# Expert-loop load and scatter semaphores shared by block pairs, routed-sum buffer folded into the result buffer, and final additions rescheduled

A Trainium2 kernel in raw Bass, reviewed for correctness before it was run.

## The reference

~~~python
import numpy as np
import jax
import jax.numpy as jnp
def _softmax(x, axis=-1):
    return jax.nn.softmax(x, axis=axis)
def _gelu(x):
    return jax.nn.gelu(x, approximate=True)
def _silu(x):
    return jax.nn.silu(x)
def _sigmoid(x):
    return jax.nn.sigmoid(x)
def _layernorm(x, axis=-1, eps=1e-05):
    m = jnp.mean(x, axis=axis, keepdims=True)
    v = jnp.var(x, axis=axis, keepdims=True)
    return (x - m) / jnp.sqrt(v + eps)
def _scatter_add(tgt, idx, src, axis=0):
    return tgt.at[idx].add(src)
def _segment_sum(src, seg, n):
    return jax.ops.segment_sum(src, seg, n)
kernel_name = 'mk_seq_preln_d1_jaxref_r8_9956cf'
def setup_inputs(seed: int=0):
    np.random.seed(seed)
    _w = jnp.asarray
    def _L0_attn_setup():
        import jax, jax.numpy as jnp
        import numpy as np
        NUM_HEADS = 16
        EPS = 1e-06
        def _split_heads(t, h):
            b, s, d = t.shape
            return t.reshape(b, s, h, d // h).transpose(0, 2, 1, 3)
        key = jax.random.key(seed)
        ks = jax.random.split(key, 6)
        b, s, d = (4, 512, 128)
        scale = 1.0 / np.sqrt(d)
        return {'x': jax.random.normal(ks[0], (b, s, d), dtype=jnp.float32), 'wq': jax.random.normal(ks[1], (d, d), dtype=jnp.float32) * scale, 'wk': jax.random.normal(ks[2], (d, d), dtype=jnp.float32) * scale, 'wv': jax.random.normal(ks[3], (d, d), dtype=jnp.float32) * scale, 'wo': jax.random.normal(ks[4], (d, d), dtype=jnp.float32) * scale, 'bo': jnp.zeros((d,), dtype=jnp.float32)}
    _L0_attn_in = _L0_attn_setup()
    def _L0_ffn_setup():
        import jax, jax.numpy as jnp
        import numpy as np
        D_MODEL = 128
        N_EXPERTS = 16
        TOP_K = 2
        EXPERT_DIM = 128
        SHARED_DIM = 256
        B, T = (2, 128)
        key = jax.random.key(seed)
        ks = jax.random.split(key, 7)
        std = 0.02
        return {'x': jax.random.normal(ks[0], (B, T, D_MODEL), dtype=jnp.float32), 'router_w': jax.random.normal(ks[1], (N_EXPERTS, D_MODEL), dtype=jnp.float32) * std, 'gate_up_w': jax.random.normal(ks[2], (N_EXPERTS, D_MODEL, 2 * EXPERT_DIM), dtype=jnp.float32) * std, 'down_w': jax.random.normal(ks[3], (N_EXPERTS, EXPERT_DIM, D_MODEL), dtype=jnp.float32) * std, 'shared_gate_w': jax.random.normal(ks[4], (SHARED_DIM, D_MODEL), dtype=jnp.float32) * std, 'shared_up_w': jax.random.normal(ks[5], (SHARED_DIM, D_MODEL), dtype=jnp.float32) * std, 'shared_down_w': jax.random.normal(ks[6], (D_MODEL, SHARED_DIM), dtype=jnp.float32) * std}
    _L0_ffn_in = _L0_ffn_setup()
    _d = {'L0_attn_x': _L0_attn_in['x'], 'L0_attn_wq': _L0_attn_in['wq'], 'L0_attn_wk': _L0_attn_in['wk'], 'L0_attn_wv': _L0_attn_in['wv'], 'L0_attn_wo': _L0_attn_in['wo'], 'L0_attn_bo': _L0_attn_in['bo'], 'L0_ffn_router_w': _L0_ffn_in['router_w'], 'L0_ffn_gate_up_w': _L0_ffn_in['gate_up_w'], 'L0_ffn_down_w': _L0_ffn_in['down_w'], 'L0_ffn_shared_gate_w': _L0_ffn_in['shared_gate_w'], 'L0_ffn_shared_up_w': _L0_ffn_in['shared_up_w'], 'L0_ffn_shared_down_w': _L0_ffn_in['shared_down_w']}
    _x0 = _d['L0_attn_x']
    _d['L0_attn_x'] = jax.random.normal(jax.random.fold_in(jax.random.key(seed), 1), (16, 256, 128), dtype=_x0.dtype)
    del _x0
    return _d
def reference(L0_attn_x, L0_attn_wq, L0_attn_wk, L0_attn_wv, L0_attn_wo, L0_attn_bo, L0_ffn_router_w, L0_ffn_gate_up_w, L0_ffn_down_w, L0_ffn_shared_gate_w, L0_ffn_shared_up_w, L0_ffn_shared_down_w):
    def _L0_attn_ref(x, wq, wk, wv, wo, bo):
        import jax, jax.numpy as jnp
        import numpy as np
        NUM_HEADS = 16
        EPS = 1e-06
        def _split_heads(t, h):
            b, s, d = t.shape
            return t.reshape(b, s, h, d // h).transpose(0, 2, 1, 3)
        h = NUM_HEADS
        q = _split_heads(x @ wq.T, h)
        k = _split_heads(x @ wk.T, h)
        v = _split_heads(x @ wv.T, h)
        qf = jax.nn.elu(q) + 1.0
        kf = jax.nn.elu(k) + 1.0
        k_sum = jnp.sum(kf, axis=-2)
        denom = jnp.sum(qf * k_sum[:, :, None, :], axis=-1, keepdims=True) + EPS
        kv = jnp.einsum('bhsd,bhse->bhde', kf, v)
        q_kv = jnp.einsum('bhsd,bhde->bhse', qf, kv)
        out = q_kv / denom
        b, _, s, dh = out.shape
        out = out.transpose(0, 2, 1, 3).reshape(b, s, h * dh)
        return out @ wo.T + bo
    def _L0_ffn_ref(x, router_w, gate_up_w, down_w, shared_gate_w, shared_up_w, shared_down_w):
        import jax, jax.numpy as jnp
        import numpy as np
        D_MODEL = 128
        N_EXPERTS = 16
        TOP_K = 2
        EXPERT_DIM = 128
        SHARED_DIM = 256
        B, T = (2, 128)
        Bb, Tt, C = x.shape
        N = Bb * Tt
        E = gate_up_w.shape[0]
        logits = jnp.einsum('btc,ec->bte', x, router_w)
        top_vals, top_idx = jax.lax.top_k(logits, TOP_K)
        gates = jax.nn.sigmoid(top_vals)
        xf = x.reshape(N, C)
        sel = top_idx.reshape(N, TOP_K)
        gw = gates.reshape(N, TOP_K)
        w_full = jnp.zeros((N, E), dtype=x.dtype).at[jnp.arange(N)[:, None], sel].add(gw)
        gu = jnp.einsum('nc,ech->neh', xf, gate_up_w)
        gate, up = jnp.split(gu, 2, axis=-1)
        h = jax.nn.silu(gate) * up
        out_all = jnp.einsum('neh,ehc->nec', h, down_w)
        moe = jnp.einsum('ne,nec->nc', w_full, out_all).reshape(Bb, Tt, C)
        sg = jnp.einsum('btc,sc->bts', x, shared_gate_w)
        su = jnp.einsum('btc,sc->bts', x, shared_up_w)
        shared = jnp.einsum('bts,cs->btc', jax.nn.silu(sg) * su, shared_down_w)
        return moe + shared
    x = L0_attn_x
    x = x + _L0_attn_ref(_layernorm(x, axis=-1), L0_attn_wq, L0_attn_wk, L0_attn_wv, L0_attn_wo, L0_attn_bo)
    x = x + _L0_ffn_ref(_layernorm(x, axis=-1), L0_ffn_router_w, L0_ffn_gate_up_w, L0_ffn_down_w, L0_ffn_shared_gate_w, L0_ffn_shared_up_w, L0_ffn_shared_down_w)
    return x
_drawn_inputs = setup_inputs
def setup_inputs(seed=0):
    import zlib
    import numpy as np
    out = dict(_drawn_inputs(seed))
    spreads = {'L0_attn_bo': (0.0, 0.1)}
    factors = {'L0_attn_wq': 3.425,
     'L0_ffn_router_w': 8.0,
     'L0_ffn_gate_up_w': 8.0,
     'L0_ffn_down_w': 8.0,
     'L0_ffn_shared_gate_w': 6.899,
     'L0_ffn_shared_up_w': 6.837,
     'L0_ffn_shared_down_w': 6.81}
    for name, (base, spread) in spreads.items():
        noise = np.random.default_rng([zlib.crc32(name.encode()), seed]).standard_normal(out[name].shape)
        drawn = base * np.exp(spread * noise) if base else spread * noise
        out[name] = jnp.asarray(drawn.astype(out[name].dtype))
    for name, factor in factors.items():
        out[name] = (out[name] * factor).astype(out[name].dtype)
    return out
~~~

## The kernel before

This version passed the check below.

Parts that the change does not touch are left out, as marked.

~~~python
import concourse.bass as bass
from concourse import mybir
from contextlib import ExitStack
P = 128
D = 128
HEADS = 16
HD = D // HEADS
BATCHES, SEQ = 16, 256
TOKENS = BATCHES * SEQ
EXPERTS, TOP_K = 16, 2
EXP_DIM = 128
SHARED = 256
LN_EPS, ATT_EPS = 1e-5, 1e-6
QUAD = 4
QTOK = QUAD * P
NQ = TOKENS // QTOK
SPQ = QTOK // SEQ
RK = D + HEADS
REGION = TOKENS + P
REGION_BLOCKS = REGION // P
ROW = D + 2
SKIP = 1 << 20
PAIRS = TOP_K * TOKENS
MAX_BLOCKS = PAIRS // P + EXPERTS - 1
BODY = 16
TURNS = -(-MAX_BLOCKS // BODY)
BLOCKS = TURNS * BODY
HALF = 2 * P
HALVES = TOKENS // HALF
AHEAD = 5
AFTER = AHEAD + TURNS - 1
ACT_PADS = 6
LATER = 2
LEAD = 4
C_IDENT, C_TRI, C_MASK = 0, P, 2 * P
C_IOTA = C_MASK + RK
C_BASE = C_IOTA + EXPERTS
C_SLOT = C_BASE + EXPERTS
C_CUM = C_SLOT + 1
C_ALL = C_CUM + 2 * EXPERTS
W_Q, W_KV, W_O, W_R = 0, D, 3 * D, 4 * D
W_ALL = 4 * D + EXPERTS
F_EXP = 2 * EXP_DIM + D
F_SG = EXPERTS * F_EXP
F_SU = F_SG + SHARED
F_SD = F_SU + SHARED
F_ALL = F_SD + SHARED // P * D
def preln_block(nc, x, w_att, bo, w_ffn, consts, tokid, out):
    F32, BF16 = mybir.dt.float32, mybir.dt.bfloat16
    U32, I32 = mybir.dt.uint32, mybir.dt.int32
    ALU, ACT, AX = mybir.AluOpType, mybir.ActivationFunctionType, mybir.AxisListType
    x_v = x.rearrange("(q b p j) c -> q p b (j c)", b=SPQ, p=P, j=2)
    out_v = out.rearrange("(q b p j) c -> q p b (j c)", b=SPQ, p=P, j=2)
    with ExitStack() as ctx:
        def sb(name, shape, dt=F32):
            return ctx.enter_context(nc.sbuf_tensor(name, shape, dt))
        def pb(name, shape):
            return ctx.enter_context(nc.psum_tensor(name, shape, F32))
        def sem(name):
            return ctx.enter_context(nc.semaphore(name))
        routed = nc.dram_tensor("routed", ((EXPERTS + 1) * REGION, ROW), F32, kind="Internal").ap()
        results = nc.dram_tensor("results", (PAIRS, D), F32, kind="Internal").ap()
        res_v = results.rearrange("(k q b p j) c -> k q p b (j c)", k=TOP_K, b=SPQ, p=P, j=2)
        X = sb("X", [P, NQ * QTOK])
        X1 = sb("X1", [P, NQ * QTOK])
        ZT = sb("ZT", [P, NQ * QTOK])
        WA = sb("WA", [P, W_ALL])
        WF = sb("WF", [P, F_ALL])
        CN = sb("CN", [P, C_ALL])
        TOK = sb("TOK", [P, NQ * QUAD * TOP_K], U32)
# ... lines 71 to 76 left out
        ident = CN[:, C_IDENT:C_IDENT + P]
        a_stat = sb("a_stat", [P, NQ * QUAD, 6])
        a_mv = sb("a_mv", [P, NQ * QUAD, 2])
        a_rs = sb("a_rs", [P, 6, NQ * QUAD])
        XN = sb("XN", [P, 2, QUAD, D])
        XNT = sb("XNT", [P, 2, QTOK])
        rq = sb("rq", [P, QTOK])
        eq = sb("eq", [P, QTOK])
        rk = sb("rk", [P, QUAD, D])
        ek = sb("ek", [P, QUAD, D])
        QF = sb("QF", [P, 2, QTOK])
        KF = sb("KF", [P, 2, QUAD, D])
        V = sb("V", [P, 2, QUAD, D + 4])
        KV = sb("KV", [P, SPQ, RK])
        den = sb("den", [P, QUAD, HEADS])
        rden = sb("rden", [P, QUAD, HEADS])
        att = sb("att", [P, QUAD, D])
        attT = sb("attT", [P, QTOK])
        c_stat = sb("c_stat", [P, QUAD, 6])
        c_mv = sb("c_mv", [P, QUAD, 2])
        c_rs = sb("c_rs", [P, 6, QUAD])
        Z = sb("Z", [P, 2, QUAD, TOP_K, ROW])
        zT = sb("zT", [P, QTOK])
        top = sb("top", [P, QUAD, 8])
        top_i = sb("top_i", [P, QUAD, 8], U32)
# ... lines 102 to 107 left out
        ROWS = sb("ROWS", [P, 2, QUAD, TOP_K], U32)
        gate_e = sb("gate_e", [P, QUAD, TOP_K])
        gate_1 = sb("gate_1", [P, QUAD, TOP_K])
        pad = sb("pad", [P, ROW])
        pad_at = sb("pad_at", [1, EXPERTS], I32)
        nb_a = sb("nb_a", [EXPERTS, P], I32)
        nb_b = sb("nb_b", [EXPERTS, P], I32)
        nb = sb("nb", [EXPERTS, P])
        before = sb("before", [P, EXPERTS])
        before_nb = sb("before_nb", [P, EXPERTS])
        blk = sb("blk", [P, 8])
        table_f = sb("table_f", [P, 2])
        table_b = sb("table_b", [1, LEAD + P], I32)
        table_e = sb("table_e", [1, LEAD + P], I32)
        XS = sb("XS", [P, BODY, ROW])
        Y = sb("Y", [P, BODY, D])
        xhT = sb("xhT", [P, 2, 2, P])
        sg = sb("sg", [P, 2, EXP_DIM])
        h = sb("h", [P, 2, EXP_DIM])
        sh_s = sb("sh_s", [P, 2 * HALF])
        sh_h = sb("sh_h", [P, 2 * HALF])
        YL = sb("YL", [P, NQ, TOP_K, QTOK])
        ysum = sb("ysum", [P, 2, QTOK])
        pT = pb("pT", [P, 512])
        pQ = pb("pQ", [P, 512])
        pKVN = pb("pKVN", [P, QUAD, 256])
        pKV = pb("pKV", [P, 2, 256])
        pN = pb("pN", [P, QUAD, 256])
        pZ = pb("pZ", [P, 512])
        pO = pN[:, 0:2, :].rearrange("p a c -> p (a c)")
        pAT = pKV[:, :, :].rearrange("p a c -> p (a c)")
        pL = pZ[:, 0:QUAD * EXPERTS].rearrange("p (t e) -> p t e", e=EXPERTS)
        pR = pZ[:, 128:128 + QUAD * EXPERTS].rearrange("p (t e) -> p t e", e=EXPERTS)
        pXH = pT[:, 0:2 * P].rearrange("p (a c) -> p a c", a=2)
        pGU = [pQ, pZ]
        pY = pKVN[:, 0, 0:D]
        pSG = [pKVN[:, 2:4, :].rearrange("p a c -> p (a c)"), pQ]
        pSU = [pN[:, 0:2, :].rearrange("p a c -> p (a c)"), pN[:, 2:4, :].rearrange("p a c -> p (a c)")]
        pSD = pAT[:, 0:2 * D]
        s_cn, s_tok, s_wa, s_wf = sem("s_cn"), sem("s_tok"), sem("s_wa"), sem("s_wf")
        waited = sem("waited")
        s_x = sem("s_x")
        s_ones, s_tri, s_bo, s_bo_all = sem("s_ones"), sem("s_tri"), sem("s_bo"), sem("s_bo_all")
        s_xb = sem("s_xb")
        a_stats, a_aggr, a_rstd, a_norm = sem("a_stats"), sem("a_aggr"), sem("a_rstd"), sem("a_norm")
        a_ln, a_y, a_n1, a_n2 = sem("a_ln"), sem("a_y"), sem("a_n1"), sem("a_n2")
        a_shift = sem("a_shift")
        c_ln, c_y, c_n1, c_n2 = sem("c_ln"), sem("c_y"), sem("c_n1"), sem("c_n2")
        a_T, a_xT, a_q, a_kv = sem("a_T"), sem("a_xT"), sem("a_q"), sem("a_kv")
        a_rk, a_ek, a_rq, a_eq, a_v = sem("a_rk"), sem("a_ek"), sem("a_rq"), sem("a_eq"), sem("a_v")
        a_kf, a_qf = sem("a_kf"), sem("a_qf")
        b_kv, b_mask1, b_mask, b_num = sem("b_kv"), sem("b_mask1"), sem("b_mask"), sem("b_num")
        b_den, b_rden, b_att = sem("b_den"), sem("b_rden"), sem("b_att")
        b_T, b_aT, b_wo = sem("b_T"), sem("b_aT"), sem("b_wo")
        c_x1, c_stats, c_aggr, c_rstd = sem("c_x1"), sem("c_stats"), sem("c_aggr"), sem("c_rstd")
        c_z, c_zdup, c_T, c_zT, c_zT2 = sem("c_z"), sem("c_zdup"), sem("c_T"), sem("c_zT"), sem("c_zT2")
        c_lg, c_top, c_idx = sem("c_lg"), sem("c_top"), sem("c_idx")
        c_oh, c_ch, c_rank, c_chq, c_cha = sem("c_oh"), sem("c_ch"), sem("c_rank"), sem("c_chq"), sem("c_cha")
        c_slot, c_slotk, c_rows = sem("c_slot"), sem("c_slotk"), sem("c_rows")
        c_ge, c_g1, c_pay = sem("c_ge"), sem("c_g1"), sem("c_pay")
        scat = [sem("scat0"), sem("scat1")]
        t_cnt, t_nba, t_nbb, t_nb, t_cum = sem("t_cnt"), sem("t_nba"), sem("t_nbb"), sem("t_nb"), sem("t_cum")
        t_v, t_tab, t_row, t_table, t_pad, t_pads = (sem("t_v"), sem("t_tab"), sem("t_row"),
                                                     sem("t_table"), sem("t_pad"), sem("t_pads"))
        xs = [sem(f"xs{j}") for j in range(BODY)]
        ysc = [sem(f"ysc{j}") for j in range(BODY)]
        s_T, s_xhT, s_gu, s_silu, s_h = sem("s_T"), sem("s_xhT"), sem("s_gu"), sem("s_silu"), sem("s_h")
        s_D, s_y = sem("s_D"), sem("s_y")
        h_gu, h_silu, h_h, h_d, h_add = sem("h_gu"), sem("h_silu"), sem("h_h"), sem("h_d"), sem("h_add")
        yl = [sem(f"yl{q}") for q in range(NQ)]
        c_sum, c_out, s_out = sem("c_sum"), sem("c_out"), sem("s_out")
        def wait(eng, semaphore, count):
            if not isinstance(count, int) or count > 0:
                eng.wait_ge(semaphore, count)
        def quad(t, q):
            return t[:, bass.ds(q * QTOK, QTOK)]
        def steps(eng, step):
            for s in range(4):
                step(s, s % 2)
            with eng.Fori(0, 1) as it:
                for u in range(2):
                    step(it * 2 + (4 + u), (4 + u) % 2)
            for s in range(6, NQ + 3):
                step(s, s % 2)
        def unit(u):
            return range(u * QUAD, (u + 1) * QUAD) if u < 2 else range((2 * u - 2) * QUAD, 2 * u * QUAD)
        def final(s):
            return isinstance(s, int) and s == NQ + 1
        def stats(s):
            return isinstance(s, int) and 0 < 2 * s < NQ
        def wait_apart(eng, semaphore, count):
            eng.wait_ge(semaphore, count)
            eng.sem_inc(waited, 1)
        def has(s, lag):
            return not isinstance(s, int) or 0 <= s - lag < NQ
        def values(eng, row, start, count, most):
            return nc.values_load_multi_w_load_instructions(
                row[0:1, bass.ds(start, count)], engines=(eng.engine,), min_val=0, max_val=most,
                skip_runtime_bounds_check_because="the table is clamped where it is made")[1]
        def pads(eng, first, count):
            for at in values(eng, pad_at, first, count, EXPERTS * REGION - P):
                eng.dma_start(routed[bass.ds(at, P), :], pad[:, :]).then_inc(t_pads, 16)
        block = ctx.enter_context(nc.Block())
        @block.sync
        def _(sp):
            sp.dma_start(quad(X, 0).rearrange("p (b f) -> p b f", b=SPQ), x_v[0]).then_inc(s_x, 16)
            sp.dma_start(bo_row[0:1, :], bo).then_inc(s_bo, 16)
            sp.wait_ge(s_x, 16)
            with sp.Fori(1, NQ) as q:
                sp.dma_start(quad(X, q).rearrange("p (b f) -> p b f", b=SPQ),
                             x_v[bass.ds(q, 1)].rearrange("o p b f -> (o p) b f")).then_inc(s_x, 16)
                wait_apart(sp, s_x, q * 16 + 16)
            sp.dma_start(WF[:, :], w_ffn).then_inc(s_wf, 16)
            sp.wait_ge(t_pad, 2)
            pads(sp, 0, EXPERTS - ACT_PADS)
            sp.dma_start(routed[EXPERTS * REGION:EXPERTS * REGION + P, :], pad[:, :]).then_inc(t_pads, 16)
            sp.wait_ge(t_pads, 16 * (EXPERTS + 1))
            for s_ in scat:
                sp.wait_ge(s_, 16 * QUAD * TOP_K * NQ // 2)
            sp.wait_ge(t_table, 2)
            def load(it):
                at = values(sp, table_b, it * BODY + LEAD, BODY, EXPERTS * REGION_BLOCKS)
                for j in range(BODY):
                    wait(sp, ysc[j], it * 16)
                    sp.dma_start(XS[:, j, :], routed[bass.ds(at[j] * P, P), :]).then_inc(xs[j], 16)
            load(0)
            with sp.Fori(1, TURNS) as it:
                load(it)
            for s_ in ysc:
                sp.wait_ge(s_, 16 * TURNS)
            for q in range(NQ):
                for k in range(TOP_K):
                    sp.dma_start(YL[:, q, k, :].rearrange("p (b f) -> p b f", b=SPQ), res_v[k, q]).then_inc(yl[q], 16)
            with sp.Fori(0, NQ) as q:
                wait_apart(sp, c_out, q + 1)
                sp.dma_start(out_v[bass.ds(q, 1)].rearrange("o p b f -> (o p) b f"),
                             quad(X1, q).rearrange("p (b f) -> p b f", b=SPQ)).then_inc(s_out, 16)
            sp.wait_ge(s_out, 16 * NQ)
        @block.gpsimd
        def _(pool):
            pool.wait_ge(s_bo_all, 2)
            bo_q = bo_all[:, :].unsqueeze(1).to_broadcast([P, QUAD, D])
            with pool.Fori(0, NQ) as q:
                pool.wait_ge(s_x, q * 16 + 16)
                nc.gpsimd.tensor_tensor(quad(X1, q).rearrange("p (t c) -> p t c", t=QUAD),
                                        quad(X, q).rearrange("p (t c) -> p t c", t=QUAD),
                                        bo_q, ALU.add).then_inc(s_xb, 1)
            def dispatch(q, par):
                pool.wait_ge(c_rows, q + 1)
                pool.wait_ge(c_pay, q + 1)
                wait_apart(pool, c_zdup, q + 1)
                for t in range(QUAD):
                    for k in range(TOP_K):
                        nc.gpsimd.indirect_dma_start(
                            routed, bass.IndirectOffsetOnAxis(ap=ROWS[:, par, t, k:k + 1], axis=0),
                            Z[:, par, t, k, :], None).then_inc(scat[par], 16)
            with pool.Fori(0, NQ // 2) as it:
                for par in range(2):
                    dispatch(it * 2 + par, par)
            with pool.Fori(0, TURNS) as it:
                for j in range(BODY):
                    if j % 2 == 0:
                        wait_apart(pool, s_y, it * BODY + (j + 2))
                    nc.gpsimd.indirect_dma_start(
                        results, bass.IndirectOffsetOnAxis(ap=XS[:, j, D:D + 1].bitcast(U32), axis=0),
                        Y[:, j, :], None, bounds_check=PAIRS - 1, oob_is_err=False).then_inc(ysc[j], 16)
            for q in range(NQ):
                pool.wait_ge(yl[q], 16 * TOP_K)
                if q >= 2:
                    pool.wait_ge(c_out, q - 1)
                nc.gpsimd.tensor_tensor(ysum[:, q % 2, :], YL[:, q, 0, :], YL[:, q, 1, :], ALU.add).then_inc(c_sum, 1)
        @block.scalar
        def _(act):
            act.dma_start(CN[:, :], consts).then_inc(s_cn, 16)
            act.dma_start(WA[:, :], w_att).then_inc(s_wa, 16)
            act.dma_start(TOK[:, :], tokid).then_inc(s_tok, 16)
            def rstd(mv, rs, aggr, ln, y, q, tiles=range(QUAD)):
                t = slice(tiles.start, tiles.stop)
                act.wait_ge(aggr, q + 1)
                nc.scalar.activation(rs[:, 0, t], mv[:, t, 1], ACT.Ln, bias=eps[:, 0:1]).then_inc(ln, 1)
                act.wait_ge(ln, q + 1)
                nc.scalar.activation(rs[:, 1, t], rs[:, 0, t], ACT.Exp, scale=-0.5).then_inc(y, 1)
            act.preload_act_table_set("natural_log_exp_and_others")
            rstd(a_mv, a_rs, a_aggr, a_ln, a_y, 0, unit(0))
            def norm1(q, par):
                if isinstance(q, int):
                    act.wait_ge(a_shift, q + 1 if q < 2 else q // 2 + 2)
                wait(act, a_T, q - 1)
                for t in range(QUAD):
                    i = nc.scalar.activation(XN[:, par, t, :], X[:, bass.ds(q * QTOK + t * D, D)], ACT.Identity,
                                             bias=a_rs[:, 5, bass.ds(q * QUAD + t, 1)],
                                             scale=a_rs[:, 4, bass.ds(q * QUAD + t, 1)])
                i.then_inc(a_norm, 1)
            norm1(0, 0)
# ... lines 302 to 308 left out
            def step(s, par):
# ... lines 310 to 333 left out
                if att_:
# ... lines 335 to 337 left out
                    nc.scalar.copy(attT[:, :], pAT).then_inc(b_aT, 1)
                if coming and not (isinstance(s, int) and s == 0):
                    norm1(s + 1, 1 - par)
                if last:
# ... lines 342 to 349 left out
                if last:
                    q = s - 2
                    act.wait_ge(c_zT, q + 1)
                    nc.scalar.copy(quad(ZT, q), zT[:, :]).then_inc(c_zT2, 1)
            steps(act, step)
            def silu(n, j):
# ... lines 356 to 358 left out
            def scaled(n, j):
                act.wait_ge(s_D, n + 1)
                nc.scalar.activation(Y[:, j, :], pY, ACT.Copy, scale=XS[:, j, D + 1:D + 2]).then_inc(s_y, 1)
            def shared(i, pair=0):
                act.wait_ge(h_gu, i + 1)
# ... lines 364 to 371 left out
            def body(it, first):
                for j in range(BODY):
                    n = it * BODY + j
                    if not first and j == 5:
                        shared(it + (AHEAD - 1))
                    if not (first and j < 1):
                        silu(n - 1, (j - 1) % BODY)
                    if not (first and j < 4):
                        scaled(n - 4, (j - 4) % BODY)
            body(0, True)
            with act.Fori(1, TURNS) as it:
                body(it, False)
            silu(BLOCKS - 1, BODY - 1)
            for k in range(4, 0, -1):
                scaled(BLOCKS - k, BODY - k)
            for i in range(AFTER, HALVES):
                shared(i, i % 2)
        @block.vector
        def _(dve):
# ... lines 391 to 398 left out
            nc.vector.memset(pad[:, D:D + 1].bitcast(U32), SKIP).then_inc(s_ones, 1)
            def bn_stats(src, at, stat, stats, tiles=range(QUAD)):
                for t in tiles:
                    i = nc.vector.bn_stats(stat[:, t, :], src[:, bass.ds(at + t * D, D)])
# ... lines 403 to 408 left out
            def newton1(mv, rs, y, n1, q, tiles=range(QUAD)):
                t = slice(tiles.start, tiles.stop)
                dve.wait_ge(y, q + 1)
                nc.vector.scalar_tensor_tensor(rs[:, 2, t], mv[:, t, 1], LN_EPS, rs[:, 1, t], ALU.add, ALU.mult).then_inc(n1, 1)
            def newton2(rs, n1, n2, q, tiles=range(QUAD)):
                t = slice(tiles.start, tiles.stop)
                dve.wait_ge(n1, q + 1)
                nc.vector.scalar_tensor_tensor(rs[:, 3, t], rs[:, 2, t], -0.5, rs[:, 1, t], ALU.mult, ALU.mult).then_inc(n2, 1)
            def newton3(rs, n2, rstd, q, tiles=range(QUAD)):
                t = slice(tiles.start, tiles.stop)
                dve.wait_ge(n2, q + 1)
                nc.vector.scalar_tensor_tensor(rs[:, 4, t], rs[:, 3, t], 1.5, rs[:, 1, t], ALU.add, ALU.mult).then_inc(rstd, 1)
            def shift1(u):
                t = slice(unit(u).start, unit(u).stop)
                dve.wait_ge(a_rstd, u + 1)
                nc.vector.scalar_tensor_tensor(a_rs[:, 5, t], a_mv[:, t, 0], -1.0, a_rs[:, 4, t], ALU.mult, ALU.mult).then_inc(a_shift, 1)
            def residual(q):
                dve.wait_ge(b_wo, q + 1)
                dve.wait_ge(s_xb, q + 1)
                nc.vector.tensor_tensor(quad(X1, q), pO, quad(X1, q), ALU.add).then_inc(c_x1, 1)
            def norm2(q, par, turn):
                dve.wait_ge(c_rstd, q + 1)
# ... lines 431 to 445 left out
            def attend1(q):
                dve.wait_ge(b_num, q + 1)
                nc.vector.tensor_scalar(den[:, :, :], pN[:, :, D:RK], ATT_EPS, None, ALU.add).then_inc(b_den, 1)
                dve.wait_ge(b_den, q + 1)
                nc.vector.reciprocal(rden[:, :, :], den[:, :, :]).then_inc(b_rden, 1)
# ... lines 451 to 457 left out
            def features_q(q, par):
                dve.wait_ge(a_eq, q + 1)
                wait(dve, b_num, q - 1)
                nc.vector.scalar_tensor_tensor(QF[:, par, :], pQ[:, :], 1.0, eq[:, :], ALU.add, ALU.max).then_inc(a_qf, 1)
            def features_k(q, par):
                dve.wait_ge(a_ek, q + 1)
                wait(dve, b_kv, q - 1)
                nc.vector.scalar_tensor_tensor(KF[:, par, :, :], pKVN[:, :, 0:D], 1.0, ek[:, :, :],
                                               ALU.add, ALU.max).then_inc(a_kf, 1)
            def route(q, par):
                wait_apart(dve, c_lg, q + 1)
# ... lines 469 to 477 left out
                dve.wait_ge(c_ge, q + 1)
                nc.vector.tensor_scalar(gate_1[:, :, :], gate_e[:, :, :], 1.0, None, ALU.add).then_inc(c_g1, 1)
                dve.wait_ge(c_idx, q + 1)
                nc.vector.tensor_tensor(
# ... lines 482 to 487 left out
                dve.wait_ge(c_oh, q + 1)
                nc.vector.tensor_tensor(chosen[:, :, :], onehot[:, :, 0, :], onehot[:, :, 1, :], ALU.add).then_inc(c_ch, 1)
                dve.wait_ge(c_ch, q + 1)
                with nc.allow_low_precision("counts up to 32 are exact in bfloat16"):
                    nc.vector.tensor_reduce(chosen_q[:, :], chosen[:, :, :].rearrange("p t e -> p e t"), AX.X, ALU.add).then_inc(c_chq, 1)
            def rows1(q):
                dve.wait_ge(c_rank, q + 1)
                nc.vector.tensor_tensor(
                    slot[:, :, :], pR,
                    CN[:, C_BASE:C_BASE + EXPERTS].unsqueeze(1).to_broadcast([P, QUAD, EXPERTS]), ALU.add).then_inc(c_slot, 1)
                dve.wait_ge(c_chq, q + 1)
                nc.vector.tensor_tensor(chosen_all[:, :], chosen_all[:, :], chosen_q[:, :], ALU.add).then_inc(c_cha, 1)
            def rows2(q):
                dve.wait_ge(c_slot, q + 1)
# ... lines 502 to 504 left out
            def rows3(q, par):
                dve.wait_ge(c_slotk, q + 1)
                with nc.allow_low_precision("row numbers are whole and below 2 ** 24"):
                    nc.vector.tensor_reduce(ROWS[:, par, :, :], slot_k[:, :, :, :], AX.X, ALU.add).then_inc(c_rows, 1)
            def step(s, par):
                this, att_, last, tail, coming = has(s, 0), has(s, 1), has(s, 2), has(s, 3), has(s, -1)
# ... lines 511 to 555 left out
            def dve_turn(s, par):
                q = s - 2
                return (q - 1) * 64 if par == 1 else q * 64
            def statistics(u):
                wait_apart(dve, s_x, unit(u).stop // QUAD * 16)
# ... lines 561 to 575 left out
            steps(dve, step)
            def transposed(n, j, rows=True, hid=True):
                a, b = (0 if rows else 1), (2 if hid else 1)
                dve.wait_ge(s_T, n + 1)
                wait(dve, s_D, n - 4)
# ... lines 581 to 589 left out
            def shared_add(i):
                dve.wait_ge(h_d, i + 1)
                x1 = X1[:, bass.ds(i * HALF, HALF)]
                nc.vector.tensor_tensor(x1, pSD, x1, ALU.add).then_inc(h_add, 1)
            dve.wait_ge(t_cnt, 1)
            cnt = pZ[0:EXPERTS, 0:P]
            nc.vector.tensor_scalar(nb_a[:, :], cnt, float(P - 1), None, ALU.add).then_inc(t_nba, 1)
            nc.vector.tensor_tensor(pad_at[0:1, :], pZ[0:1, 256:256 + EXPERTS], CN[0:1, C_BASE:C_BASE + EXPERTS],
                                    ALU.add).then_inc(t_pad, 1)
            dve.wait_ge(t_nba, 1)
            nc.vector.tensor_single_scalar(nb_b[:, :], nb_a[:, :], 7, ALU.arith_shift_right).then_inc(t_nbb, 1)
# ... lines 601 to 606 left out
            slot_id = CN[:, C_SLOT:C_SLOT + 1]
            nc.vector.tensor_scalar(before[:, :], cum, slot_id, None, ALU.is_le).then_inc(t_v, 1)
            dve.wait_ge(t_v, 1)
            nc.vector.tensor_tensor(before_nb[:, :], before[:, :], nbs, ALU.mult).then_inc(t_v, 1)
            nc.vector.tensor_reduce(blk[:, 0:1], before[:, :], AX.X, ALU.add).then_inc(t_v, 1)
            dve.wait_ge(t_v, 3)
            nc.vector.tensor_reduce(blk[:, 1:2], before_nb[:, :], AX.X, ALU.add).then_inc(t_v, 1)
            nc.vector.tensor_scalar(blk[:, 2:3], blk[:, 0:1], float(REGION_BLOCKS), slot_id, ALU.mult, ALU.add).then_inc(t_v, 1)
            nc.vector.tensor_scalar(table_f[:, 1:2], blk[:, 0:1], float(EXPERTS - 1), float(F_EXP), ALU.min, ALU.mult)
            dve.wait_ge(t_v, 5)
# ... lines 617 to 624 left out
                if i + 1 < AHEAD:
                    shared_h(i + 1, (i + 1) % 2)
                if i + 1 < AHEAD:
                    shared_add(i)
            def body(it, first):
                for j in range(BODY):
                    n = it * BODY + j
                    if not first and j == 6:
                        shared_h(it + (AHEAD - 1))
                    if j == (3 if first else 9):
                        shared_add(it + (AHEAD - 1))
                    transposed(n, j, hid=not (first and j < 3))
                    if not (first and j < 2):
                        hidden(n - 2, (j - 2) % BODY)
            body(0, True)
            with dve.Fori(1, TURNS) as it:
                body(it, False)
            for k in range(3):
                transposed(BLOCKS + k, k, rows=False)
                if k < 2:
                    hidden(BLOCKS - 2 + k, BODY - 2 + k)
            def total(q, par):
                dve.wait_ge(c_sum, q + 1)
                nc.vector.tensor_tensor(quad(X1, q), quad(X1, q), ysum[:, par, :], ALU.add).then_inc(c_out, 1)
            for i in range(AFTER, HALVES):
                shared_h(i, i % 2)
                if i > AFTER:
                    shared_add(i - 1)
                if i - AFTER >= LATER:
                    total(i - AFTER - LATER, (i - AFTER - LATER) % 2)
            shared_add(HALVES - 1)
            dve.wait_ge(h_add, HALVES)
            for q in range(HALVES - AFTER - LATER, NQ):
                total(q, q % 2)
        @block.tensor
        def _(pe):
            pe.wait_ge(s_ones, 2)
            pe.wait_ge(s_bo, 16)
            pe.wait_ge(s_cn, 16)
            pe.wait_ge(s_wa, 16)
            def shared_gu_part(i, part, pair=0):
                f, w0, bank = part // 2, (F_SG, F_SU)[part % 2], (pSG, pSU)[part % 2][pair]
                if part == 0:
                    wait(pe, h_h, i - 1 if isinstance(i, int) else i)
                l = nc.tensor.matmul(bank[:, f * HALF:(f + 1) * HALF], WF[:, w0 + f * P:w0 + (f + 1) * P],
                                     ZT[:, bass.ds(i * HALF, HALF)], start=True, stop=True)
                if part == 3:
                    l.then_inc(h_gu, 1)
            def shared_d_part(i, t):
                if t == 0:
                    pe.wait_ge(h_h, i + 1)
                    wait(pe, h_add, i)
                for f in range(2):
                    l = nc.tensor.matmul(pSD[:, t * D:(t + 1) * D],
                                         sh_h[:, f * HALF + t * P:f * HALF + (t + 1) * P],
# ... lines 680 to 694 left out
            def step(s, par):
# ... lines 696 to 710 left out
                if has(s, 3):
                    q = s - 3
                    pe.wait_ge(c_ch, q + 1)
                    wait(pe, c_cha, q)
                    nc.tensor.matmul(pR, tri[:, :], chosen[:, :, :], start=True, stop=False)
                    for t in range(QUAD - 1):
                        nc.tensor.matmul(pR[:, t + 1:QUAD, :], ones[:, :],
                                         chosen[:, t:t + 1, :].to_broadcast([P, QUAD - 1 - t, EXPERTS]),
                                         start=False, stop=False)
                    nc.tensor.matmul(pR, ones[:, :], chosen_all[:, :].unsqueeze(1).to_broadcast([P, QUAD, EXPERTS]),
                                     start=False, stop=True).then_inc(c_rank, 1)
                if has(s, 1):
                    q = s - 1
# ... lines 724 to 738 left out
                if final(s):
                    pe.wait_ge(c_x1, NQ)
                    pe.wait_ge(s_wf, 16)
                    pe.wait_ge(c_zT2, 1)
# ... lines 743 to 759 left out
                    for t in range(QUAD):
                        i = nc.tensor.matmul(pL[:, t, :], zT[:, t * P:(t + 1) * P], WA[:, W_R:W_R + EXPERTS],
                                             start=True, stop=True)
                    i.then_inc(c_lg, 1)
                if final(s):
                    shared_gu(1)
                if has(s, 1):
                    q = s - 1
                    pe.wait_ge(b_aT, q + 1)
                    for t in range(QUAD):
                        i = nc.tensor.matmul(pO[:, t * P:(t + 1) * P], attT[:, t * P:(t + 1) * P], WA[:, W_O:W_O + D],
                                             start=True, stop=True)
                    i.then_inc(b_wo, 1)
                if has(s, -1):
                    tokens_t(s + 1, par1)
            nc.tensor.matmul(pQ[:, 0:D], ones_row[0:1, :], bo_row[0:1, :], start=True, stop=True).then_inc(s_bo_all, 1)
            tokens_t(0, 0)
            pe.wait_ge(s_tri, 1)
            pe.wait_ge(s_bo_all, 2)
            steps(pe, step)
            def transposes(n, it, j, rows=True, hid=True):
                if rows:
                    pe.wait_ge(xs[j], it * 16 + 16)
                wait(pe, s_xhT, n)
                if rows:
                    i = nc.tensor.transpose(pXH[:, 0, :], XS[:, j, 0:D], ident)
                if hid:
                    pe.wait_ge(s_h, n - 2)
                    i = nc.tensor.transpose(pXH[:, 1, :], h[:, (j - 3) % 2, :], ident)
                i.then_inc(s_T, 1)
            def gate_up(n, j, w):
                nc.tensor.matmul(pGU[j % 2][:, 0:2 * EXP_DIM], xhT[:, j % 2, 0, :],
                                 WF[:, bass.ds(w, 2 * EXP_DIM)], start=True, stop=True).then_inc(s_gu, 1)
            def down(n, j, w):
                wait(pe, s_y, n)
                nc.tensor.matmul(pY, xhT[:, (j + 3) % 2, 1, :], WF[:, bass.ds(w + 2 * EXP_DIM, D)],
                                 start=True, stop=True).then_inc(s_D, 1)
            def body(it, first):
                w = values(pe, table_e, it * BODY, BODY + LEAD, (EXPERTS - 1) * F_EXP)
                for j in range(BODY):
                    n = it * BODY + j
                    if not first and 1 <= j <= 4:
                        shared_gu_part(it + (AHEAD - 1), j - 1)
                    if (1 <= j <= 2) if first else (7 <= j <= 8):
                        shared_d_part(it + (AHEAD - 1), j - (1 if first else 7))
                    transposes(n, it, j, hid=not (first and j < 3))
                    if not (first and j < 1):
                        gate_up(n - 1, (j - 1) % BODY, w[j - 1 + LEAD])
                    if not (first and j < 4):
                        down(n - 4, (j - 4) % BODY, w[j - 4 + LEAD])
            pe.wait_ge(c_cha, NQ)
            pe.wait_ge(c_slot, NQ)
            nc.tensor.matmul(pZ[0:EXPERTS, 0:P], chosen_all[:, :], ones[:, :], start=True, stop=True)
            nc.tensor.matmul(pZ[0:1, 256:256 + EXPERTS], ones[:, 0:1], chosen_all[:, :], start=True, stop=True).then_inc(t_cnt, 1)
            pe.wait_ge(c_zT2, NQ)
            pe.wait_ge(t_nb, 1)
            pe.wait_ge(t_pad, 2)
# ... lines 817 to 829 left out
            body(0, True)
            with pe.Fori(1, TURNS) as it:
                body(it, False)
            w = values(pe, table_e, BLOCKS, LEAD, (EXPERTS - 1) * F_EXP)
            for k in range(4):
                if k < 3:
                    transposes(BLOCKS + k, 0, k, rows=False)
                else:
                    pe.wait_ge(s_xhT, BLOCKS + k)
                if k == 0:
                    gate_up(BLOCKS - 1, BODY - 1, w[LEAD - 1])
                down(BLOCKS - 4 + k, BODY - 4 + k, w[LEAD - 4 + k])
            pe.wait_ge(h_h, AFTER)
            shared_gu(AFTER)
            shared_gu(AFTER + 1)
            for i in range(AFTER, HALVES):
                shared_d(i)
                if i + 2 < HALVES:
                    shared_gu(i + 2)
def kernel(L0_attn_x, L0_attn_wq, L0_attn_wk, L0_attn_wv, L0_attn_wo, L0_attn_bo, L0_ffn_router_w,
# ... lines 850 to 860 left out
    w_ffn = np.ascontiguousarray(np.concatenate(
        [experts, t(L0_ffn_shared_gate_w), t(L0_ffn_shared_up_w), s_down], axis=1))
    i, c = np.arange(P)[:, None], np.arange(P)[None, :]
    e = np.arange(EXPERTS)[None, :]
    consts = np.zeros((P, C_ALL), f32)
    consts[:, C_IDENT:C_IDENT + P] = i == c
# ... lines 867 to 873 left out
    consts[0:EXPERTS, C_CUM + EXPERTS:C_ALL] = i[:EXPERTS] == e
    q, b, j, k = np.meshgrid(np.arange(NQ), np.arange(SPQ), np.arange(2), np.arange(TOP_K), indexing="ij")
    tokid = (k * TOKENS + q * QTOK + b * SEQ + j).reshape(1, -1) + 2 * i
    arrays = {
        "x": np.ascontiguousarray(np.asarray(L0_attn_x).reshape(TOKENS, D)),
# ... lines 879 to 883 left out
    }
    nc = bacc.Bacc("TRN2", target_bir_lowering=False, num_devices=1)
    args = [nc.dram_tensor(n, a.shape, mybir.dt.from_np(a.dtype), kind="ExternalInput").ap() for n, a in arrays.items()]
    out = nc.dram_tensor("out", (TOKENS, D), mybir.dt.float32, kind="ExternalOutput").ap()
    preln_block(nc, *args, out)
    r = run_bass_kernel_spmd(nc, [arrays], core_ids=[0])
    return r.results[0]["out"].reshape(BATCHES, SEQ, D)
~~~

## The change

The change halves the semaphores and waits in the expert block loop: two neighbouring blocks share one load semaphore and one scatter semaphore, and each is waited on once per pair. It drops the two-slot `ysum` buffer by summing the two routed results in place in `YL`, so GpSimd no longer waits for Vector to release a slot. The final additions into `X1` are spread through the last shared-expert halves by `due`, and each waits only for the shared additions of its own 512 tokens.

~~~diff
--- before.py
+++ after.py
@@ -29,9 +29,8 @@
 HALVES = TOKENS // HALF
 AHEAD = 5
 AFTER = AHEAD + TURNS - 1
 ACT_PADS = 6
-LATER = 2
 LEAD = 4
 C_IDENT, C_TRI, C_MASK = 0, P, 2 * P
 C_IOTA = C_MASK + RK
 C_BASE = C_IOTA + EXPERTS
@@ -126,9 +125,9 @@
         h = sb("h", [P, 2, EXP_DIM])
         sh_s = sb("sh_s", [P, 2 * HALF])
         sh_h = sb("sh_h", [P, 2 * HALF])
         YL = sb("YL", [P, NQ, TOP_K, QTOK])
-        ysum = sb("ysum", [P, 2, QTOK])
+        ysum = YL[:, :, 0, :]
         pT = pb("pT", [P, 512])
         pQ = pb("pQ", [P, 512])
         pKVN = pb("pKVN", [P, QUAD, 256])
         pKV = pb("pKV", [P, 2, 256])
@@ -168,10 +167,10 @@
         scat = [sem("scat0"), sem("scat1")]
         t_cnt, t_nba, t_nbb, t_nb, t_cum = sem("t_cnt"), sem("t_nba"), sem("t_nbb"), sem("t_nb"), sem("t_cum")
         t_v, t_tab, t_row, t_table, t_pad, t_pads = (sem("t_v"), sem("t_tab"), sem("t_row"),
                                                      sem("t_table"), sem("t_pad"), sem("t_pads"))
-        xs = [sem(f"xs{j}") for j in range(BODY)]
-        ysc = [sem(f"ysc{j}") for j in range(BODY)]
+        xs = [sem(f"xs{j}") for j in range(BODY // 2)]
+        ysc = [sem(f"ysc{j}") for j in range(BODY // 2)]
         s_T, s_xhT, s_gu, s_silu, s_h = sem("s_T"), sem("s_xhT"), sem("s_gu"), sem("s_silu"), sem("s_h")
         s_D, s_y = sem("s_D"), sem("s_y")
         h_gu, h_silu, h_h, h_d, h_add = sem("h_gu"), sem("h_silu"), sem("h_h"), sem("h_d"), sem("h_add")
         yl = [sem(f"yl{q}") for q in range(NQ)]
@@ -227,15 +226,16 @@
             sp.wait_ge(t_table, 2)
             def load(it):
                 at = values(sp, table_b, it * BODY + LEAD, BODY, EXPERTS * REGION_BLOCKS)
                 for j in range(BODY):
-                    wait(sp, ysc[j], it * 16)
-                    sp.dma_start(XS[:, j, :], routed[bass.ds(at[j] * P, P), :]).then_inc(xs[j], 16)
+                    if j % 2 == 0:
+                        wait(sp, ysc[j // 2], it * 32)
+                    sp.dma_start(XS[:, j, :], routed[bass.ds(at[j] * P, P), :]).then_inc(xs[j // 2], 16)
             load(0)
             with sp.Fori(1, TURNS) as it:
                 load(it)
             for s_ in ysc:
-                sp.wait_ge(s_, 16 * TURNS)
+                sp.wait_ge(s_, 32 * TURNS)
             for q in range(NQ):
                 for k in range(TOP_K):
                     sp.dma_start(YL[:, q, k, :].rearrange("p (b f) -> p b f", b=SPQ), res_v[k, q]).then_inc(yl[q], 16)
             with sp.Fori(0, NQ) as q:
@@ -269,14 +269,12 @@
                     if j % 2 == 0:
                         wait_apart(pool, s_y, it * BODY + (j + 2))
                     nc.gpsimd.indirect_dma_start(
                         results, bass.IndirectOffsetOnAxis(ap=XS[:, j, D:D + 1].bitcast(U32), axis=0),
-                        Y[:, j, :], None, bounds_check=PAIRS - 1, oob_is_err=False).then_inc(ysc[j], 16)
+                        Y[:, j, :], None, bounds_check=PAIRS - 1, oob_is_err=False).then_inc(ysc[j // 2], 16)
             for q in range(NQ):
                 pool.wait_ge(yl[q], 16 * TOP_K)
-                if q >= 2:
-                    pool.wait_ge(c_out, q - 1)
-                nc.gpsimd.tensor_tensor(ysum[:, q % 2, :], YL[:, q, 0, :], YL[:, q, 1, :], ALU.add).then_inc(c_sum, 1)
+                nc.gpsimd.tensor_tensor(ysum[:, q, :], YL[:, q, 0, :], YL[:, q, 1, :], ALU.add).then_inc(c_sum, 1)
         @block.scalar
         def _(act):
             act.dma_start(CN[:, :], consts).then_inc(s_cn, 16)
             act.dma_start(WA[:, :], w_att).then_inc(s_wa, 16)
@@ -642,21 +640,24 @@
             for k in range(3):
                 transposed(BLOCKS + k, k, rows=False)
                 if k < 2:
                     hidden(BLOCKS - 2 + k, BODY - 2 + k)
-            def total(q, par):
+            def total(q):
                 dve.wait_ge(c_sum, q + 1)
-                nc.vector.tensor_tensor(quad(X1, q), quad(X1, q), ysum[:, par, :], ALU.add).then_inc(c_out, 1)
+                dve.wait_ge(h_add, 2 * q + 2)
+                nc.vector.tensor_tensor(quad(X1, q), quad(X1, q), ysum[:, q, :], ALU.add).then_inc(c_out, 1)
+            def due(k):
+                return max(0, k - 1) + max(0, k - 4)
             for i in range(AFTER, HALVES):
                 shared_h(i, i % 2)
                 if i > AFTER:
                     shared_add(i - 1)
-                if i - AFTER >= LATER:
-                    total(i - AFTER - LATER, (i - AFTER - LATER) % 2)
+                k = i - AFTER
+                for q in range(due(k - 1), due(k)):
+                    total(q)
             shared_add(HALVES - 1)
-            dve.wait_ge(h_add, HALVES)
-            for q in range(HALVES - AFTER - LATER, NQ):
-                total(q, q % 2)
+            for q in range(due(HALVES - 1 - AFTER), NQ):
+                total(q)
         @block.tensor
         def _(pe):
             pe.wait_ge(s_ones, 2)
             pe.wait_ge(s_bo, 16)
@@ -777,10 +778,10 @@
             pe.wait_ge(s_tri, 1)
             pe.wait_ge(s_bo_all, 2)
             steps(pe, step)
             def transposes(n, it, j, rows=True, hid=True):
-                if rows:
-                    pe.wait_ge(xs[j], it * 16 + 16)
+                if rows and j % 2 == 0:
+                    pe.wait_ge(xs[j // 2], it * 32 + 32)
                 wait(pe, s_xhT, n)
                 if rows:
                     i = nc.tensor.transpose(pXH[:, 0, :], XS[:, j, 0:D], ident)
                 if hid:
~~~

## The check

The check is the build for the chip, then a run in the instruction-level simulator with its race detector on. The run must end, and the outputs must be finite and agree with the reference within bounds. The ways it can end:

A. it passes
B. a data race: two accesses to the same memory (SBUF, PSUM or DRAM) that nothing orders, a PSUM bank conflict among them
C. a semaphore race: a wait that different increments can meet, or an increment or clear that is not ordered with a wait and can change what the wait sees
D. deadlock or hang: instructions wait on each other for ever, whether the build finds the cycle, the simulator stops, or the run times out
E. NaN or inf turns up in an output or on the way
F. wrong values: finite, but they differ from the reference by more than the check allows
G. a read of memory that was never written or still holds another tile's data, or an access out of bounds
H. the build refuses the kernel: no space, an operand or instruction that the hardware rules do not allow, or a check of the builder such as low-precision accumulation
I. the chip stops the program with an error

## The review, before the run

Constants: NQ = 8, BODY = 16, MAX_BLOCKS = 79, TURNS = 5, BLOCKS = 80, HALVES = 16, AFTER = 9.

**Load semaphores `xs`.** Each `xs[j // 2]` receives two DMAs of 16 per turn. PE waits at even j for `it * 32 + 32`, which is every increment issued so far on that semaphore. The DMA page of the Trainium skill warns that two transfers sharing a semaphore can satisfy a partial wait early. No partial value is waited on here. Next-turn increments cannot arrive early, because `load(it + 1)` waits for both scatters of the pair. Those scatters follow `s_y`, which follows `s_D`, which follows this PE wait. Odd j has no wait of its own, but PE issues it after the even wait that covered both loads.

**Scatter semaphores `ysc`.** There are two scatters of 16 per turn, and SP waits `it * 32` at even j before writing both XS slots. Scatters of turn `it` need `load(it)`, so the count cannot pass `it * 32` before the wait. The final wait of `32 * TURNS` = 160 equals 2 × 16 × 5, so all of `results` has landed before `YL` is loaded.

**XS and Y reuse.** The earlier readers of XS[:, j] are the PE transpose, the ACT scale operand and the Pool offset. All precede the scatter completion that SP waits for. ACT rewrites Y[:, j] only after `s_D`, which depends on the PE wait on `xs`, the SP load and the SP wait on `ysc`. That chain covers both members of the pair.

**Deadlock in the pair loop.** The tightest case is the last pair. Block 30 needs scatters 14 and 15, hence `s_y` ≥ 16, hence `down(15)`, which PE issues at n = 19. Block 16 needs scatters 0 and 1, whose downs come at n = 4 and 5. Neither closes a cycle.

**`YL` in place.** `ysum = YL[:, :, 0, :]` is an AP of three dims, and `ysum[:, q, :]` is exactly `YL[:, q, 0, :]`. Output and first input coincide element for element, with no shifted overlap. Each q has its own storage and is loaded once, so removing the `c_out` wait frees no live slot. Pool waits `yl[q]` ≥ 32 before summing, and DVE waits `c_sum` ≥ q + 1 before reading.

**Final additions.** `due(k)` for k = 0..6 gives 0, 0, 1, 2, 3, 5, 7.
- i = 11: total 0; i = 12: total 1; i = 13: total 2.
- i = 14: totals 3 and 4; i = 15: totals 5 and 6.
- After the loop: total 7.

Every q occurs once and in order, so SP's `c_out` ≥ q + 1 still means quad q.

`total(q)` waits `h_add` ≥ 2q + 2, meaning `shared_add(2q + 1)` has finished. At i = 15, total 6 needs 14, and `shared_add(14)` is already issued, making 15. Total 7 needs 16 and follows `shared_add(15)`. No wait depends on a later DVE instruction. The same-engine read of X1 has its semaphore, which the VectorE page of the Trainium skill says is needed.

**Blocking on `c_sum`.** Its chain is `yl`, all of `ysc`, then `s_y` = 80. The DVE work for all 80 blocks precedes this loop, and PE and ACT finish theirs before the remaining halves. No cycle appears.

**Other points.**
- SBUF use and semaphore count both fall.
- PSUM use, tables, gating and dtypes are unchanged.
- The sums use the same operands in the same order.
- Two waits before one vector instruction already occur in `residual`.
- The register wait before a load DMA keeps its earlier form.

The place of least trust is the unwaited odd block: its load, transpose and Y rewrite all lean on the even member's waits. The chain above closes it.

Chances: A 93%, B 2%, C 2%, D 1%, E 0.2%, F 0.8%, G 0.3%, H 0.6%, I 0.1%.

Forecast: A.

## The result

The version passed the check.

## Which parts matter

Each of these was run through the same check:

- the change without its part at lines 130 to 173 (from `ysum = sb("ysum", [P, 2, QTOK])`) of the kernel before: was refused by the build ("IndexError: index 2 for dimension 1 is out of range [0, 2) for [128, 2, 512]. Note bass does not support negative indexing. /   line 889, in kernel: preln_block(nc, *args, out) /   line 246, in preln_block: @block.gpsimd")
- the change without its part at lines 231 to 232 (from `wait(sp, ysc[j], it * 16)`) of the kernel before: was refused by the build ("IndexError: list index out of range /   line 888, in kernel: preln_block(nc, *args, out) /   line 210, in preln_block: @block.sync")
- the change without its part at lines 237 to 278 (from `sp.wait_ge(s_, 16 * TURNS)`) of the kernel before: was refused by the build ("IndexError: list index out of range /   line 891, in kernel: preln_block(nc, *args, out) /   line 246, in preln_block: @block.gpsimd")

## Why

**Load semaphores.** `xs[j // 2]` now collects two loads per turn, 32 counts in all. PE waits once, at even j, with `pe.wait_ge(xs[j // 2], it * 32 + 32)`. That is every count issued on the semaphore up to then, so neither load can stand in for the other. The next turn's counts stay away, because `load(it + 1)` first passes `wait(sp, ysc[j // 2], it * 32)` for the same pair. Those scatters wait for `s_y`, which follows `s_D`, which follows the PE wait. The odd block has no wait of its own but is transposed after the even one in PE's code. A wait of `it * 32 + 16` could have been met with the odd block still in flight (not run).

**Scatter semaphores.** Two scatters per turn add 32 to `ysc[j // 2]`. SP waits for `it * 32` before it overwrites either slot of `XS`, which protects the odd slot although only the even j waits. `Y` is covered by the same chain: `scaled` needs `s_D`, whose matmul follows the load, which follows the SP wait.

**The end of the block loop.** `sp.wait_ge(s_, 32 * TURNS)` asks for 160, which is 2 × 16 × 5. Had 16 * TURNS stayed, 80 would already have been passed: `load(4)` waits for 128. The `YL` loads could then have read `results` beside the last turn's scatters (not run).

**No cycle.** The load of blocks 2m + 16 and 2m + 17 needs `down(2m + 1)`, which PE issues at n = 2m + 5. To get there PE needs loads only up to block 2m + 5. The pairing delays a load but never makes it wait for itself.

**Sum in place.** `ysum = YL[:, :, 0, :]` gives each q storage of its own, loaded once. Output and first input are the same elements, and `yl[q]` at 32 covers both loads. The dropped `c_out` wait guarded the reuse of a two-slot buffer that no longer exists. With two slots and no such wait, q = 2 would have overwritten slot 0, perhaps unread (not run).

**Final additions.** `due(0)` to `due(6)` are 0, 0, 1, 2, 3, 5, 7. Totals 0, 1 and 2 fall at i = 11, 12 and 13, totals 3 and 4 at i = 14, totals 5 and 6 at i = 15, and total 7 after the loop. Each q occurs once and in order, so SP's `c_out` count of q + 1 still names quad q. A quad is 512 tokens and a half 256, so `dve.wait_ge(h_add, 2 * q + 2)` covers both halves. For total 7 this wait matters most, since `shared_add(15)` stands just before it on the same engine.

**What the runs settle.** The full change passed. The three runs with a part left out all stopped at the build with an index error. With the old `ysum` buffer, the new index q reaches 2 in a dimension of 2. With the old `xs[j]` and `ysc[j]` in SP's load, or with the old scatter part on GpSimd (a run that also put back SP's `16 * TURNS` and the old sum), the eight-entry lists are indexed past their end. These runs show that the rest of the change does not build when one of these three parts is left out. The first part also holds the lists of `xs` and `ysc`, whose length its error does not test, and no run left out the PE wait or the Vector part. They do not test any single wait value, and they say nothing about the reordered totals. The ordering argument rests on the printed code and on the pass.

## On a chip

The paired waits should carry over to a chip: the DMA page of the Trainium skill warns of transfers that share a semaphore, but each wait here asks for the full count of all transfers issued so far. Nothing shown measures the in-place GpSimd addition on a chip, nor whether the new schedule saves time.

## The review in hindsight

The forecast was right. The step that decided it was the check that "No partial value is waited on here", joined with the chain that keeps the next turn's counts away. The count of `due` for every i and the comparison of 2q + 2 with the `shared_add` calls already issued closed the other main risk.

One small flaw: the review calls the last pair "the tightest case" for deadlock. Every pair has the same distance: the load of block 2m + 16 depends on the PE position n = 2m + 5. Two sample cases were given where one general count would have closed all pairs. The conclusion does not change.

## What to carry to other kernels

When two DMAs come to share a semaphore, it is enough that each wait asks for the sum of all increments issued so far, and that no later increment can start before that wait has passed. A single wait for a pair must stand before the first member's use and cover the buffers of both. When a buffer's slots change in number, recheck its indices and the waits that guarded reuse together; here, leaving the old two-slot buffer under the new index was refused by the build.
